# A change to a kernel

A Trainium2 kernel in raw Bass. Each change is traced through the code before it is run; then its result is given, and at the end why.

## The inputs

From the reference program:

~~~python
kernel_name = 'mk_dlrm_tower_d1_rec_r8_91e5a3'
~~~

The reference program's inputs, by name, type and shape:

~~~text
r_bottom_mlp_out: float32 [512, 128]
ids: int32 [512, 27]
tbl_0: float32 [1000, 128]
tbl_1: float32 [125000, 128]
tbl_2: float32 [12500, 128]
tbl_3: float32 [12500, 128]
tbl_4: float32 [1250, 128]
tbl_5: float32 [12500, 128]
tbl_6: float32 [1000, 128]
tbl_7: float32 [12500, 128]
tbl_8: float32 [1000, 128]
tbl_9: float32 [12500, 128]
tbl_10: float32 [1250, 128]
tbl_11: float32 [12500, 128]
tbl_12: float32 [1250, 128]
tbl_13: float32 [1250, 128]
tbl_14: float32 [12500, 128]
tbl_15: float32 [1000, 128]
tbl_16: float32 [1250, 128]
tbl_17: float32 [1250, 128]
tbl_18: float32 [1000, 128]
tbl_19: float32 [12500, 128]
tbl_20: float32 [1000, 128]
tbl_21: float32 [1250, 128]
tbl_22: float32 [1250, 128]
tbl_23: float32 [1250, 128]
tbl_24: float32 [1250, 128]
tbl_25: float32 [1250, 128]
tbl_26: float32 [1000, 128]
W_top1: float32 [607, 512]
b_top1: float32 [512]
W_top2: float32 [512, 256]
b_top2: float32 [256]
W_top3: float32 [256, 1]
~~~

## The kernel

This version passes the check below.

~~~python
from contextlib import ExitStack
import concourse.bass as bass
from concourse import mybir
F32 = mybir.dt.float32
I32 = mybir.dt.int32
ALU = mybir.AluOpType
ACT = mybir.ActivationFunctionType
P = 128
Q = 32
F = 27
D = 128
PACK = P // Q
HF = (F - 1) // 2
SLOTS = HF + 1
NC = (SLOTS + PACK - 1) // PACK
SPARE = Q - F
R = 125
MAXC = 10
GROUP = 3
HOT = 8
EARLY = (0, 0, 2, 2, 2, 1, 1, 2)
AHEAD = ((1, 0, 0, 0, 0), (2, 0, 1, 1, 0), (0, 1, 1, 1, 0), (0, 1, 1, 1, 0))
def bottom_places():
    places, first = [], 0
    used = SLOTS % PACK
    if used:
        places.append((0, Q * (PACK - used), Q * used, NC - 1))
        first = Q * (PACK - used)
    for k in range(SLOTS):
        count = min(SPARE, D - first)
        if count > 0:
            places.append((first, count, Q * (k % PACK) + F, k // PACK))
            first += count
    assert first == D
    return places
def build_tower(nc, bottom, ids, ids_hot, tables, gathered, hot, w_bottom, w_inter, b1, w2, b2, w3, ident_in, hot_row_in, mask_in, out):
    B = bottom.shape[0]
    T = B // P
    N1 = w_inter.shape[2]
    M1 = N1 // P
    N2 = w2.shape[2]
    M2 = N2 // P
    G = len(gathered)
    H = len(hot)
    GROUPS = [list(range(f, min(f + 4, G))) for f in range(0, G, 4)]
    NG = len(GROUPS)
    NROWS = 3
    NTAB = 3
    HALF = Q // 2
    chunks = [tables[f].shape[0] // R for f in hot]
    WT = max(chunks) * D
    before = [sum(chunks[:n]) for n in range(H + 1)]
    NGROUP = 2
    by_vector, by_scalar = [], []
    for n in range(H):
        by_vector += [(n, range(0, 3)), (n, range(6, 8))] + [(n, range(8, c)) for c in chunks[n:n + 1] if c > 8]
        by_scalar += [(n, range(3, 6))]
    def group_of(made, n, c):
        return next(((j, c - some[0]) for j, (m, some) in enumerate(made) if m == n and c in some), None)
    def used_up(made, j):
        n, some = made[j]
        return before[n] + some[-1] + 1
    def made_before(made, n):
        return sum(m < n for m, _ in made)
    F32R = mybir.dt.float32r
    with ExitStack() as ctx:
        def sb(name, shape, dt=F32):
            return ctx.enter_context(nc.sbuf_tensor(name, shape, dt))
        def ps(name, shape):
            return ctx.enter_context(nc.psum_tensor(name, shape, F32))
        def sem(name):
            return ctx.enter_context(nc.semaphore(name))
        ids_sb = sb("ids_sb", [P, T, F], I32)
        rows = sb("rows", [P, NROWS, G, D])
        xt = sb("xt", [D, T, P, F])
        bot = sb("bot", [P, T, D])
        bot_t = sb("bot_t", [D, T, P])
        ident = sb("ident", [P, P])
        wb = sb("wb", [P, 2, N1])
        wbs = sb("wbs", [P, N1])
        wi = sb("wi", [P, NC, N1])
        w2_sb = sb("w2_sb", [P, M1, N2])
        w3_sb = sb("w3_sb", [P, M2])
        b1_sb = sb("b1_sb", [P, M1])
        b2_sb = sb("b2_sb", [P, M2])
        z = sb("z", [P, NC, T, P])
        h1 = sb("h1", [P, 2, M1, P])
        h2 = sb("h2", [P, 2, M2, P])
        y_sb = sb("y_sb", [1, B])
        mask = sb("mask", [P, NC], I32)
        hot_row = sb("hot_row", [P, 2, 2, MAXC])
        ids_i = sb("ids_i", [H, B], I32)
        ids_r = sb("ids_r", [H, B], F32R)
        spread = sb("spread", [H, H, P], F32R)
        tab = sb("tab", [R, NTAB, WT])
        tab_hi = sb("tab_hi", [R, 3, WT], F32R)
        tab_lo = sb("tab_lo", [R, 3, WT], F32R)
        onehot_v = sb("onehot_v", [R, NGROUP, GROUP, B], F32R)
        onehot_s = sb("onehot_s", [R, NGROUP, GROUP, B], F32R)
        distance = sb("distance", [R, GROUP, B])
        NTP = 2
        HM = M1 // 2
        tp = [ps(f"tp{k}", [P, 4, P]) for k in range(NTP)]
        gram = ps("gram", [P, Q, Q])
        h1_bank = [ps(f"h1_bank{k}", [P, 512]) for k in range(2)]
        h1_ps = [h1_bank[k][:, 0:HM * P].rearrange("p (m b) -> p m b", m=HM) for k in range(2)]
        h2_ps = ps("h2_ps", [P, 512])
        y_ps = ps("y_ps", [P, 512])
        ids_ps_v = [h2_ps, y_ps]
        ids_ps_s = [gram[:, k * HALF:(k + 1) * HALF, :].rearrange("p q c -> p (q c)") for k in range(2)]
        hot_ps = h1_bank
        last_h2_ps = [h2_ps[:, 0:P], tp[0][:, 0, :]]
        ids_in = sem("ids_in")
        ident_in_s = sem("ident_in")
        bot_in = sem("bot_in")
        wb_in = sem("wb_in")
        wi_in = sem("wi_in")
        w2_in = sem("w2_in")
        small_in = sem("small_in")
        row_in = [[sem(f"row_in{t}_{g}") for g in range(NG)] for t in range(T)]
        ids_hot_in = sem("ids_hot_in")
        hot_row_in_s = sem("hot_row_in_s")
        mask_in_s = sem("mask_in_s")
        tab_in = [sem(f"tab_in{k}") for k in range(NTAB)]
        ids_cast = sem("ids_cast")
        ids_v_spread = sem("ids_v_spread")
        ids_s_spread = sem("ids_s_spread")
        hi_ready = sem("hi_ready")
        lo_ready = sem("lo_ready")
        onehot_v_ready = sem("onehot_v_ready")
        onehot_s_ready = sem("onehot_s_ready")
        distance_ready = sem("distance_ready")
        onehot_used = sem("onehot_used")
        hot_copied = sem("hot_copied")
        turned = sem("turned")
        tp_copied_v = sem("tp_copied_v")
        tp_copied_s = sem("tp_copied_s")
        wbs_ready = sem("wbs_ready")
        wbs_placed = sem("wbs_placed")
        bottom_placed = sem("bottom_placed")
        z_zeroed = sem("z_zeroed")
        gram_ready = sem("gram_ready")
        far_columns = sem("far_columns")
        packed = sem("packed")
        h1_done = sem("h1_done")
        h1_v_ready = sem("h1_v_ready")
        h1_s_ready = sem("h1_s_ready")
        h2_done = sem("h2_done")
        h2_ready = sem("h2_ready")
        y_done = sem("y_done")
        y_ready = sem("y_ready")
        last_h2_done = sem("last_h2_done")
        last_h2_ready = [sem(f"last_h2_ready{m}") for m in range(M2)]
        out_done = sem("out_done")
        def bank(t, g):
            return 1 + t * NG + g
        early_before = [sum(EARLY[:n]) for n in range(H + 1)]
        assert early_before[H] + sum(map(sum, AHEAD)) == bank(T - 1, NG - 1) + 1
        def early(n):
            return range(early_before[n], early_before[n + 1])
        def ahead(t, parts):
            first = early_before[H] + sum(map(sum, AHEAD[:t]))
            return range(first + sum(AHEAD[t][:parts[0]]), first + sum(AHEAD[t][:parts[-1] + 1]))
        def copied_by(n):
            return (tp_copied_v, n // 2 + 1) if n % 2 == 0 else (tp_copied_s, (n + 1) // 2)
        def evacuate(copy, eng, n):
            eng.wait_ge(turned, n + 1)
            if n == 0:
                return copy(bot_t[:, :, :], tp[0][:, 0:T, :])
            t, g = (n - 1) // NG, (n - 1) % NG
            fs = GROUPS[g]
            src = tp[n % NTP][:, 0:len(fs), :].rearrange("d f b -> d b f")
            return copy(xt[:, t, :, fs[0]:fs[-1] + 1], src)
        def pack_operands(t, s, g, first):
            n = len(range(g, SLOTS, PACK))
            src = gram[Q * s:Q * s + F, :, first + g:first + g + PACK * (n - 1) + 1:PACK].rearrange("i q c -> i c q")
            return z[Q * g:Q * g + F, 0:n, t, Q * s:Q * s + Q], src, n
        block = ctx.enter_context(nc.Block())
        @block.sync
        def _(sp):
            sp.dma_start(ids_sb[:, :, :], ids.rearrange("(t p) f -> p t f", p=P)).then_inc(ids_in, 16)
            def load_table(n):
                src = tables[hot[n]].rearrange("(p c) d -> p (c d)", c=chunks[n])
                for p0, p1 in ((0, R // 16 * 16), (R // 16 * 16, R)):
                    sp.dma_start(tab[p0:p1, n % NTAB, 0:chunks[n] * D], src[p0:p1, :]).then_inc(tab_in[n % NTAB], 16)
            sp.dma_start(ids_i[:, :], ids_hot).then_inc(ids_hot_in, 16)
            sp.dma_start(ident[:, :], ident_in).then_inc(ident_in_s, 16)
            load_table(0)
            sp.dma_start(hot_row[:, :, :, :], hot_row_in).then_inc(hot_row_in_s, 16)
            for n in range(1, min(NTAB, H)):
                load_table(n)
            sp.dma_start(bot[:, :, :], bottom.rearrange("(t p) d -> p t d", p=P)).then_inc(bot_in, 16)
            sp.dma_start(wb[:, :, :], w_bottom).then_inc(wb_in, 16)
            for n in range(NTAB, H):
                sp.wait_ge(hi_ready, n - NTAB + 1)
                sp.wait_ge(lo_ready, n - NTAB + 1)
                load_table(n)
            sp.dma_start(wi[:, :, :], w_inter).then_inc(wi_in, 16)
            sp.dma_start(mask[:, :], mask_in).then_inc(mask_in_s, 16)
            sp.wait_ge(z_zeroed, 1)
            sp.wait_ge(*copied_by(0))
            for row, count, p, c in bottom_places():
                sp.dma_start(z[p:p + count, c, :, :], bot_t[row:row + count, :, :]).then_inc(bottom_placed, 16)
            sp.wait_ge(wi_in, 16)
            sp.wait_ge(wbs_ready, 1)
            for row, count, p, c in bottom_places():
                sp.dma_start(wi[p:p + count, c, :], wbs[row:row + count, :]).then_inc(wbs_placed, 16)
            sp.dma_start(b1_sb[:, :], b1).then_inc(small_in, 16)
            sp.dma_start(b2_sb[:, :], b2).then_inc(small_in, 16)
            sp.dma_start(w3_sb[:, :], w3).then_inc(small_in, 16)
            sp.dma_start(w2_sb[:, :, :], w2).then_inc(w2_in, 16)
            sp.wait_ge(y_ready, T)
            sp.dma_start(out.rearrange("b o -> o b"), y_sb[:, :]).then_inc(out_done, 16)
            sp.wait_ge(out_done, 16)
        @block.gpsimd
        def _(pool):
            pool.wait_ge(ids_in, 16)
            for t in range(T):
                for g, fs in enumerate(GROUPS):
                    if t >= NROWS:
                        pool.wait_ge(turned, bank(t - NROWS, g) + 1)
                    for k in fs:
                        f = gathered[k]
                        pool.indirect_dma_start(
                            rows[:, t % NROWS, k, :], None, tables[f],
                            bass.IndirectOffsetOnAxis(ap=ids_sb[:, t, f:f + 1], axis=0),
                        ).then_inc(row_in[t][g], 16)
        @block.tensor
        def _(pe):
            def spread_ids(n):
                if n == 0:
                    pe.wait_ge(ids_cast, 2)
                if n >= 2:
                    pe.wait_ge(onehot_v_ready, made_before(by_vector, n - 1))
                    pe.wait_ge(onehot_s_ready, made_before(by_scalar, n - 1))
                pe.matmul(ids_ps_v[n % 2][0:R, :], spread[:, n, 0:R], ids_r[:, :], start=True,
                          stop=True).then_inc(ids_v_spread, 1)
                pe.matmul(ids_ps_s[n % 2][0:R, :], spread[:, n, 0:R], ids_r[:, :],
                          start=True,
                          stop=True).then_inc(ids_s_spread, 1)
            def turn_bank(n):
                if n >= NTP:
                    pe.wait_ge(*copied_by(n - NTP))
                if n == 0:
                    pe.wait_ge(ident_in_s, 16)
                    pe.wait_ge(bot_in, 16)
                    sources = [bot[:, t, :] for t in range(T)]
                else:
                    t, g = (n - 1) // NG, (n - 1) % NG
                    pe.wait_ge(row_in[t][g], 16 * len(GROUPS[g]))
                    sources = [rows[:, t % NROWS, f, :] for f in GROUPS[g]]
                for k, source in enumerate(sources):
                    last = pe.transpose(tp[n % NTP][:, k, :], source, ident[:, :])
                last.then_inc(turned, 1)
            for n in range(min(2, H)):
                spread_ids(n)
            for n in range(H):
                pe.wait_ge(hi_ready, n + 1)
                if n >= 2:
                    pe.wait_ge(hot_copied, n - 1)
                for c in range(chunks[n]):
                    if group_of(by_vector, n, c):
                        j, k = group_of(by_vector, n, c)
                        pe.wait_ge(onehot_v_ready, j + 1)
                        onehot = onehot_v[:, j % NGROUP, k, :]
                    else:
                        j, k = group_of(by_scalar, n, c)
                        pe.wait_ge(onehot_s_ready, j + 1)
                        onehot = onehot_s[:, j % NGROUP, k, :]
                    cols = slice(c * D, (c + 1) * D)
                    pe.matmul(hot_ps[n % 2][:, :], tab_hi[:, n % 3, cols], onehot, start=(c == 0), stop=False)
                    if c == 0:
                        pe.wait_ge(lo_ready, n + 1)
                    pe.matmul(hot_ps[n % 2][:, :], tab_lo[:, n % 3, cols], onehot,
                              start=False, stop=(c == chunks[n] - 1)).then_inc(onehot_used, 1)
                    for k, b in enumerate(early(n)):
                        if c == 2 + 3 * k:
                            turn_bank(b)
                if n + 2 < H:
                    spread_ids(n + 2)
            def grams(t):
                pe.wait_ge(*copied_by(bank(t, NG - 1)))
                pe.wait_ge(*copied_by(bank(t, NG - 2)))
                if t == 0:
                    pe.wait_ge(hot_copied, H)
                    pe.wait_ge(onehot_s_ready, len(by_scalar))
                if t >= 1:
                    pe.wait_ge(packed, PACK * t)
                for pair in (range(0, PACK // 2), range(PACK // 2, PACK)):
                    for q in range(Q):
                        for s in pair:
                            x = xt[:, t, Q * s + q, :]
                            last = pe.matmul(gram[Q * s:Q * s + F, q, 0:F], x, x, start=True, stop=True)
                    last.then_inc(gram_ready, 1)
            def layer1(t, m):
                if m == 0:
                    if t == 0:
                        pe.wait_ge(wbs_placed, 16 * len(bottom_places()))
                        pe.wait_ge(bottom_placed, 16 * len(bottom_places()))
                    pe.wait_ge(packed, PACK * (t + 1))
                if t >= 1 and m % HM == 0:
                    pe.wait_ge(h1_s_ready if m == 0 else h1_v_ready, t)
                psum, cols = h1_ps[m // HM][:, m % HM, :], slice(m * P, (m + 1) * P)
                for c in range(NC):
                    last = pe.matmul(psum, wi[:, c, cols], z[:, c, t, :], start=(c == 0), stop=(c == NC - 1))
                if m % HM == HM - 1:
                    last.then_inc(h1_done, 1)
            def layer2(t):
                if t == 0:
                    pe.wait_ge(w2_in, 16)
                pe.wait_ge(h1_s_ready, t + 1)
                pe.wait_ge(h1_v_ready, t + 1)
                if t == 0:
                    pe.wait_ge(onehot_v_ready, len(by_vector))
                if t >= 1:
                    pe.wait_ge(h2_ready, t)
                for m in range(M2):
                    for c in range(M1):
                        last = pe.matmul(h2_ps[:, m * P:(m + 1) * P], w2_sb[:, c, m * P:(m + 1) * P],
                                         h1[:, t % 2, c, :], start=(c == 0), stop=(c == M1 - 1))
                last.then_inc(h2_done, 1)
            def layer3(t):
                if t == 0:
                    pe.wait_ge(small_in, 48)
                pe.wait_ge(h2_ready, t + 1)
                if t >= 1:
                    pe.wait_ge(y_ready, t)
                for m in range(M2):
                    last = pe.matmul(y_ps[0:1, 0:P], w3_sb[:, m:m + 1], h2[:, t % 2, m, :],
                                     start=(m == 0), stop=(m == M2 - 1))
                last.then_inc(y_done, 1)
            for t in range(T):
                for n in ahead(t, [0]):
                    turn_bank(n)
                if t >= 1:
                    for m in range(M1):
                        layer1(t - 1, m)
                        for n in ahead(t, [m + 1]):
                            turn_bank(n)
                if t >= 2:
                    layer3(t - 2)
                grams(t)
                if t >= 1:
                    layer2(t - 1)
            layer3(T - 2)
            t = T - 1
            for m in range(M1):
                layer1(t, m)
            pe.wait_ge(h2_ready, t)
            for c in range(M1):
                if c % HM == 0:
                    pe.wait_ge(h1_s_ready if c == 0 else h1_v_ready, T)
                for m in range(M2):
                    last = pe.matmul(last_h2_ps[m], w2_sb[:, c, m * P:(m + 1) * P], h1[:, t % 2, c, :],
                                     start=(c == 0), stop=(c == M1 - 1))
                    if c == M1 - 1:
                        last.then_inc(last_h2_done, 1)
            pe.wait_ge(y_ready, t)
            for m in range(M2):
                pe.wait_ge(last_h2_ready[m], 1)
                last = pe.matmul(y_ps[0:1, 0:P], w3_sb[:, m:m + 1], h2[:, t % 2, m, :],
                                 start=(m == 0), stop=(m == M2 - 1))
            last.then_inc(y_done, 1)
        @block.vector
        def _(dve):
            dve.wait_ge(ids_hot_in, 16)
            dve.tensor_copy(ids_r[:, :], ids_i[:, :]).then_inc(ids_cast, 1)
            dve.memset(z[0:Q * (SLOTS % PACK), NC - 1, :, :], 0.0).then_inc(z_zeroed, 1)
            def split_low(n):
                dve.wait_ge(hi_ready, n + 1)
                if n >= 3:
                    dve.wait_ge(onehot_used, before[n - 2])
                w = chunks[n] * D
                dve.tensor_tensor(tab_lo[:, n % 3, 0:w], tab[:, n % NTAB, 0:w], tab_hi[:, n % 3, 0:w].bitcast(F32),
                                  ALU.subtract).then_inc(lo_ready, 1)
            def move_banks(banks):
                for n in banks:
                    if n % 2 == 0:
                        evacuate(dve.tensor_copy, dve, n).then_inc(tp_copied_v, 1)
            dve.wait_ge(hot_row_in_s, 16)
            for n in range(H):
                dve.wait_ge(ids_v_spread, n + 1)
                for j in range(made_before(by_vector, n), made_before(by_vector, n + 1)):
                    some = by_vector[j][1]
                    if some[0] == 6 and n + 1 < H:
                        split_low(n + 1)
                    if j >= NGROUP:
                        dve.wait_ge(onehot_used, used_up(by_vector, j - NGROUP))
                    table_rows = hot_row[0:R, 0, int(chunks[n] != MAXC), some[0]:some[-1] + 1]
                    dve.tensor_tensor(onehot_v[:, j % NGROUP, 0:len(some), :],
                                      ids_ps_v[n % 2][0:R, :].unsqueeze(1).broadcast_to([R, len(some), B]),
                                      table_rows.unsqueeze(2).broadcast_to([R, len(some), B]),
                                      ALU.is_equal).then_inc(onehot_v_ready, 1)
                    if j == 0:
                        split_low(0)
                move_banks(early(n))
                if n == H - 3:
                    dve.wait_ge(wb_in, 16)
                    dve.tensor_tensor(wbs[:, :], wb[:, 0, :], wb[:, 1, :], ALU.add).then_inc(wbs_ready, 1)
            def near_columns(t):
                if t == 0:
                    dve.wait_ge(mask_in_s, 16)
                for s in range(PACK):
                    dve.wait_ge(far_columns, PACK * t + s + 1)
                    for g in range(PACK):
                        cells, columns, n = pack_operands(t, s, g, 0)
                        where = mask[Q * g:Q * g + F, 0:n].unsqueeze(2).broadcast_to([F, n, Q])
                        last = dve.copy_predicated(cells, where, columns)
                    last.then_inc(packed, 1)
            def hidden1(t):
                if t == 0:
                    dve.wait_ge(small_in, 48)
                dve.wait_ge(h1_done, 2 * t + 2)
                if t >= 2:
                    dve.wait_ge(h2_done, t - 1)
                for k in range(HM):
                    last = dve.tensor_scalar(h1[:, t % 2, HM + k, :], h1_ps[1][:, k, :], b1_sb[:, HM + k:HM + k + 1],
                                             0.0, ALU.add, ALU.max)
                last.then_inc(h1_v_ready, 1)
            def hidden2(t):
                dve.wait_ge(h2_done, t + 1)
                if t >= 2:
                    dve.wait_ge(y_done, t - 1)
                for m in range(M2):
                    last = dve.tensor_scalar(h2[:, t % 2, m, :], h2_ps[:, m * P:(m + 1) * P],
                                             b2_sb[:, m:m + 1], 0.0, ALU.add, ALU.max)
                last.then_inc(h2_ready, 1)
            def output(t):
                dve.wait_ge(y_done, t + 1)
                dve.tensor_copy(y_sb[0:1, t * P:(t + 1) * P], y_ps[0:1, 0:P]).then_inc(y_ready, 1)
            for t in range(T):
                move_banks(ahead(t, range(M1)))
                if t >= 1:
                    hidden1(t - 1)
                if t >= 2:
                    output(t - 2)
                move_banks(ahead(t, [M1]))
                near_columns(t)
                if t >= 1:
                    hidden2(t - 1)
            output(T - 2)
            hidden1(T - 1)
            dve.wait_ge(last_h2_done, 2)
            dve.wait_ge(y_done, T - 2)
            dve.tensor_scalar(h2[:, (T - 1) % 2, 1, :], last_h2_ps[1], b2_sb[:, 1:2], 0.0,
                              ALU.add, ALU.max).then_inc(last_h2_ready[1], 1)
            output(T - 1)
        @block.scalar
        def _(act):
            def split_high(n):
                act.wait_ge(tab_in[n % NTAB], 32 * (n // NTAB + 1))
                if n >= 3:
                    act.wait_ge(onehot_used, before[n - 2])
                w = chunks[n] * D
                act.copy(tab_hi[:, n % 3, 0:w], tab[:, n % NTAB, 0:w]).then_inc(hi_ready, 1)
            act.wait_ge(ident_in_s, 16)
            act.copy(spread[:, :, :], ident[0:H, 0:H].unsqueeze(2).broadcast_to([H, H, P])).then_inc(ids_cast, 1)
            def onehots(n):
                if n == 0:
                    act.wait_ge(hot_row_in_s, 16)
                act.wait_ge(ids_s_spread, n + 1)
                j = n
                some = by_scalar[j][1]
                for k, c in enumerate(some):
                    if j >= 1:
                        act.wait_ge(onehot_s_ready, j)
                    act.activation(distance[:, k, :], ids_ps_s[n % 2][0:R, :], ACT.Abs,
                                   bias=hot_row[0:R, 1, int(chunks[n] != MAXC), c:c + 1]).then_inc(distance_ready, 1)
                act.wait_ge(distance_ready, GROUP * (j + 1))
                if j >= NGROUP:
                    act.wait_ge(onehot_used, used_up(by_scalar, j - NGROUP))
                act.activation(onehot_s[:, j % NGROUP, :, :], distance[:, :, :], ACT.Relu,
                               bias=1.0, scale=-1.0).then_inc(onehot_s_ready, 1)
            def move_banks(banks):
                for n in banks:
                    if n % 2 == 1:
                        evacuate(act.copy, act, n).then_inc(tp_copied_s, 1)
            split_high(0)
            onehots(0)
            if H > 1:
                split_high(1)
            for n in range(H):
                if n + 1 < H:
                    onehots(n + 1)
                if n + 2 < H:
                    split_high(n + 2)
                move_banks(early(n))
                act.wait_ge(onehot_used, before[n + 1])
                act.copy(xt[:, :, :, G + n], hot_ps[n % 2][:, :].rearrange("d (t b) -> d t b", t=T)).then_inc(hot_copied, 1)
            def all_far_columns(t):
                if t == 0:
                    act.wait_ge(z_zeroed, 1)
                for s in range(PACK):
                    act.wait_ge(gram_ready, 2 * t + s // (PACK // 2) + 1)
                    for g in range(PACK):
                        cells, columns, _ = pack_operands(t, s, g, HF)
                        last = act.copy(cells, columns)
                    last.then_inc(far_columns, 1)
            def hidden1(t):
                if t == 0:
                    act.wait_ge(small_in, 48)
                act.wait_ge(h1_done, 2 * t + 1)
                if t >= 2:
                    act.wait_ge(h2_done, t - 1)
                for k in range(HM):
                    last = act.activation(h1[:, t % 2, k, :], h1_ps[0][:, k, :], ACT.Relu, bias=b1_sb[:, k:k + 1])
                last.then_inc(h1_s_ready, 1)
            for t in range(T):
                move_banks(ahead(t, range(HM)))
                if t >= 1:
                    hidden1(t - 1)
                move_banks(ahead(t, range(HM, M1 + 1)))
                all_far_columns(t)
            hidden1(T - 1)
            act.wait_ge(last_h2_done, 1)
            act.wait_ge(y_done, T - 2)
            act.activation(h2[:, (T - 1) % 2, 0, :], last_h2_ps[0], ACT.Relu,
                           bias=b2_sb[:, 0:1]).then_inc(last_h2_ready[0], 1)
def kernel(**inputs):
    import numpy as np
    import concourse.bacc as bacc
    from concourse.bass_utils import run_bass_kernel_spmd
    nc = bacc.Bacc("TRN2", target_bir_lowering=False, num_devices=1)
    w1 = np.asarray(inputs["W_top1"])
    n1 = w1.shape[1]
    tables = [np.asarray(inputs[f"tbl_{f}"]) for f in range(F)]
    hot = sorted(sorted(range(F), key=lambda f: (tables[f].shape[0], f))[:HOT])
    gathered = [f for f in range(F) if f not in hot]
    order = gathered + hot
    w_inter = np.zeros((P, NC, n1), w1.dtype)
    mask = np.zeros((P, NC), np.int32)
    for k in range(SLOTS):
        for r in range(F):
            far = k <= r < k + HF
            mask[Q * (k % PACK) + r, k // PACK] = not far
            if far or (k < SLOTS - 1 and r != k + HF):
                i, j = order[r], order[k + HF if far else k]
                i, j = max(i, j), min(i, j)
                w_inter[Q * (k % PACK) + r, k // PACK] = w1[D + i * (i - 1) // 2 + j]
    c, p = np.arange(MAXC), np.arange(P)[:, None]
    hot_row = np.stack([p * MAXC + c, p * 8 + c], axis=1)
    hot_row = np.stack([hot_row, -hot_row], axis=1).astype(np.float32)
    w_bottom = np.ascontiguousarray(np.stack([w1[:D], w1[-D:]], axis=1))
    def columns(a):
        a = np.asarray(a)
        return np.ascontiguousarray(a.reshape((a.shape[0] // P, P) + a.shape[1:]).swapaxes(0, 1))
    arrays = {
        "bottom": np.asarray(inputs["r_bottom_mlp_out"]), "ids": np.asarray(inputs["ids"]),
        "w_bottom": w_bottom, "w_inter": w_inter, "b1": columns(inputs["b_top1"]),
        "w2": columns(inputs["W_top2"]), "b2": columns(inputs["b_top2"]),
        "w3": columns(np.asarray(inputs["W_top3"])[:, 0]), "ident": np.eye(P, dtype=np.float32),
    }
    arrays["ids_hot"] = np.ascontiguousarray(arrays["ids"].T[hot])
    arrays["hot_row"] = hot_row
    arrays["mask"] = mask
    for f in range(F):
        arrays[f"tbl_{f}"] = tables[f]
    ap = {k: nc.dram_tensor(k + "_dram", a.shape, mybir.dt.from_np(a.dtype), kind="ExternalInput").ap() for k, a in arrays.items()}
    out = nc.dram_tensor("y_dram", (arrays["bottom"].shape[0], 1), F32, kind="ExternalOutput").ap()
    build_tower(nc, ap["bottom"], ap["ids"], ap["ids_hot"], [ap[f"tbl_{f}"] for f in range(F)], gathered, hot,
                ap["w_bottom"], ap["w_inter"],
                ap["b1"], ap["w2"], ap["b2"], ap["w3"], ap["ident"], ap["hot_row"], ap["mask"], out)
    r = run_bass_kernel_spmd(nc, [{k + "_dram": a for k, a in arrays.items()}], core_ids=[0])
    return r.results[0]["y_dram"]
~~~

## The check

Each version is built for the chip and then run in the instruction-level simulator with its race detector on. The run must end, and the outputs must be finite and agree with the reference within bounds. A version can fail by a data race, a semaphore race, a deadlock, NaN or inf, wrong values, a read of memory that it has not written, or a refusal by the build. The simulator fills memory that was never written with NaN and refuses most reads of bytes that still belong to an earlier tile.

## Change 1, to the kernel above

~~~diff
--- before.py
+++ after.py
@@ -401,8 +401,8 @@
                 if t == 0:
                     dve.wait_ge(mask_in_s, 16)
                 for s in range(PACK):
-                    dve.wait_ge(far_columns, PACK * t + s + 1)
                     for g in range(PACK):
+                        dve.wait_ge(far_columns, PACK * (PACK * t + s) + g + 1)
                         cells, columns, n = pack_operands(t, s, g, 0)
                         where = mask[Q * g:Q * g + F, 0:n].unsqueeze(2).broadcast_to([F, n, Q])
                         last = dve.copy_predicated(cells, where, columns)
@@ -494,8 +494,7 @@
                     act.wait_ge(gram_ready, 2 * t + s // (PACK // 2) + 1)
                     for g in range(PACK):
                         cells, columns, _ = pack_operands(t, s, g, HF)
-                        last = act.copy(cells, columns)
-                    last.then_inc(far_columns, 1)
+                        act.copy(cells, columns).then_inc(far_columns, 1)
             def hidden1(t):
                 if t == 0:
                     act.wait_ge(small_in, 48)
~~~

### Trace

1. The hunks.
- Hunk 1, `near_columns` on VectorE: the `far_columns` wait moves from once per `s` to once per `(s, g)`, with value `PACK * (PACK * t + s) + g + 1`. It guards `dve.copy_predicated`, which reads PSUM `gram` and writes `z`.
- Hunk 2, `all_far_columns` on ScalarE: each `act.copy(cells, columns)` increments `far_columns`, 16 times per `t` instead of 4. These copies read `gram` and write `z`.

2. Constants. PACK = 4, HF = 13, SLOTS = 14, NC = 4. `AHEAD` has four rows; `sum(EARLY)` = 10 and `AHEAD` sums to 1+4+3+3 = 11. The assert gives 21 = `bank(T-1, NG-1) + 1` = 1 + T·NG. With G = 27 − 8 = 19, NG = 5, so T = 4.

3. Do the counts meet? ScalarE copy `(t, s, g)` is number 16t + 4s + g + 1, and the wait value is 4(4t + s) + g + 1, the same number. (0,0,0) waits for 1, (0,0,3) for 4, (1,2,1) for 26, and (3,3,3) for 64, the total of increments. Every wait can be met. Only ScalarE increments this semaphore, each time on the copy itself, so a value names one copy. The other waits, `gram_ready` per `s` and `z_zeroed`, are untouched, and no wait cycle is added because VectorE now waits for less.

4. The writes to `z`. `pack_operands` returns `z[Q * g:Q * g + F, 0:n, t, Q * s:Q * s + Q]`, with n = 4, 4, 3, 3 for g = 0..3. VectorE's `(s, g)` write overlays the cells of ScalarE's `(s, g)` write and waits for exactly that copy. ScalarE's next copy `(s, g+1)` writes partitions 32(g+1) onward, disjoint from partitions 32g..32g+26. The write-after-write on `z` stays ordered, and the merged values are unchanged.

5. Is `gram` complete when VectorE reads it? ScalarE's copy follows `act.wait_ge(gram_ready, 2 * t + s // (PACK // 2) + 1)`, and VectorE follows that copy. For s = 0, 1 the first pair's matmuls are done. TensorE may then be writing s = 2, 3, at partitions 64..90 and 96..122, which are other quadrants. The read-after-write holds through the chain.

6. Reuse of `gram` and reads of `z` by TensorE. `grams(t)` waits `packed >= PACK * t`, and `layer1(t, 0)` waits `packed >= PACK * (t + 1)`. `last.then_inc(packed, 1)` sits on VectorE's g = 3 instruction, which waits for 16t + 4s + 4, all of ScalarE's copies for that `s`. For t = 0, `packed` = 4 implies `far_columns` >= 16, so both engines have finished with `gram` before `grams(1)` overwrites it.

7. The PSUM footprint of the reads. `gram` is `[P, Q, Q]` fp32: 32·32·4 = 4096 bytes per partition, two banks, with q 0..15 in the first and q 16..31 in the second. The source is `gram[Q * s:Q * s + F, :, first + g:...:PACK]`. Its partitions depend on `s` alone, 32s..32s+26, which is quadrant s. Its `:` spans all q, hence both banks. Changing `g` changes only the columns. For s = 0, VectorE g = 0 reads columns 0, 4, 8, 12, and ScalarE g = 1 reads columns 14, 18, 22, 26.

8. Can two engines be in one bank × quadrant together? Before the change VectorE entered quadrant s only after ScalarE's four copies of `s`, and ScalarE then moved to quadrant s+1, which was a different quadrant. Now, at t = 0, s = 0, ScalarE copy g = 0 sets `far_columns` to 1 and VectorE starts `copy_predicated` on quadrant 0, both banks. ScalarE's copies g = 1, 2, 3 of the same quadrant and banks carry no wait on VectorE: the only wait in that loop is on `gram_ready`, once per `s`. VectorE's g = 0 read is therefore unordered with ScalarE's g = 1..3 reads, g = 1 with g = 2..3, and g = 2 with g = 3, on every `(t, s)`. The Trainium skill, PSUM — Partial Sum Buffer, states that two engines on one bank × quadrant at once raise `PSUM_COLLISION`. It counts a ScalarE read against a VectorE read, and disjoint columns give no protection. This is a bank conflict.

9. Remaining places. Operands, shapes and allocations are unchanged, so nothing new faces the build. `dve.wait_ge(mask_in_s, 16)` remains, and no read touches new bytes.

10. Weighing. Counts, `z` ordering and `gram` reuse all close. One fault stands: unordered ScalarE and VectorE reads of the same banks and quadrant of `gram`. The missing order is structural, present on every schedule, and first met at t = 0, s = 0. Both accesses are reads of different bytes, so the report depends on the detector treating read against read as a bank conflict. The check lists PSUM bank conflicts among data races, so the forecast is a failure of that kind.

Verdict before the run: it fails with a data race (chance of passing: 17 in 100).

### Result

The version failed with a data race.

~~~text
PsumBankConflict: PSUM bank conflict (core 0): DVE READ(gram) and the earlier Activation READ(gram) both use PSUM bank 2, partitions 0-31, and nothing orders them: the earlier instruction is Activation instruction #58 and engine DVE is only synchronized with Activation instructions through #55.
Prior Instruction I-1784 : ACT TensorCopy out=[dt.float32@z_set+196608:[[2048, 27], [512, 3], [1, 32]]] in=[dt.float32@gram_set+16:[[1024, 27], [4, 3], [32, 32]]]  update:S[far_columns]++1
Current Instruction I-1479 : DVE CopyPredicated wait:S[far_columns]>=1 out=[dt.float32@z_set:[[2048, 27], [512, 4], [1, 32]]] in=[dt.int32@mask_set:[[4, 27], [1, 4], [0, 32]], dt.float32@gram_set:[[1024, 27], [4, 4], [32, 32]]] 
~~~

## Why change 1 failed

Another version passed the same check. Against the failing version (the hunks that bear on the fault; 6 others are left out):

~~~diff
--- before.py
+++ after.py
@@ -401,8 +407,8 @@
                 if t == 0:
                     dve.wait_ge(mask_in_s, 16)
                 for s in range(PACK):
+                    dve.wait_ge(far_columns, PACK * t + s + 1)
                     for g in range(PACK):
-                        dve.wait_ge(far_columns, PACK * (PACK * t + s) + g + 1)
                         cells, columns, n = pack_operands(t, s, g, 0)
                         where = mask[Q * g:Q * g + F, 0:n].unsqueeze(2).broadcast_to([F, n, Q])
                         last = dve.copy_predicated(cells, where, columns)
@@ -494,7 +502,8 @@
                     act.wait_ge(gram_ready, 2 * t + s // (PACK // 2) + 1)
                     for g in range(PACK):
                         cells, columns, _ = pack_operands(t, s, g, HF)
-                        act.copy(cells, columns).then_inc(far_columns, 1)
+                        last = act.copy(cells, columns)
+                    last.then_inc(far_columns, 1)
             def hidden1(t):
                 if t == 0:
                     act.wait_ge(small_in, 48)
~~~

`gram` is `[P, Q, Q]` fp32, 4096 bytes per partition, two banks. `pack_operands` reads `gram[Q * s:Q * s + F, :, ...]`, so all four `g` of one `s` read the same quadrant of both banks, on ScalarE and on VectorE. After the change, VectorE's g = 0 `copy_predicated` at t = 0, s = 0 waits on ScalarE's copies only through `far_columns>=1`.

The message names that pair at t = 0, s = 0. I-1479 is VectorE's g = 0 read. I-1784 is ScalarE's g = 3 copy: `gram_set+16` is HF + 3, and `z_set+196608` is 96 × 2048, partition 96. That copy is #58, and the wait covers only #55, three earlier, the g = 0 copy.

The rule comes from the Trainium skill, PSUM — Partial Sum Buffer: two engines must not access one bank × quadrant at once, reads against reads and disjoint columns included. The message agrees.

In the original kernel, `last.then_inc(far_columns, 1)` with `dve.wait_ge(far_columns, PACK * t + s + 1)` held VectorE out of quadrant s until all four copies finished. The passing version restores both lines, which cures the conflict.

On a chip (not run), overlapping reads would raise `PSUM_COLLISION`, status 1004, and mostly return wrong data, by the same page.

The trace in hindsight. One sentence is false: step 10 says that the check lists PSUM bank conflicts among data races, but the check as printed names only a data race and does not mention bank conflicts; the forecast of that kind was still right. Step 7 supplied the footprint (quadrant set by `s` alone, both banks) and step 8 decided the case: VectorE's g = 0 read is unordered with ScalarE's g = 1..3 reads at t = 0, s = 0. The message names the g = 3 copy of that set. Step 10 left open whether the detector counts read against read on different columns as a bank conflict; the message reports READ against READ, so it does. The trace named no second fault, and the run stopped at this one, so the closures in steps 4 to 6 rest on the code, not on a run.

To carry over. When a wait between ScalarE and VectorE is made finer and both read one PSUM tensor, work out the bank and quadrant of each read, and check that the released instruction cannot share them with the other engine's remaining reads, even on different columns.
